# Masked cross attention followed by a normalised feed-forward layer with LoRA

A Trainium2 kernel in raw Bass, and a series of changes to it. Each change is traced through the code, then its result is given.

The fast path runs 128 attention steps, each covering one 128-row query tile and four heads, plus twelve closing slots; every engine walks the same slot list in its own program. TensorE makes scores and projections into PSUM banks, the Vector engine takes maxima and normalises, the Scalar engine takes exponentials, Pool splits probabilities into high and low halves, and SP transposes those halves by DMA and moves tiles. Projection and tail items rotate through three PSUM banks, `p_item` (the last tile's `w` item claims one but accumulates in `p_last`), counted by `item_made`, `item_hi` and `item_done`. The buffers `probs`, `p_half` and `pT` rotate by two, three and four. Order between engines comes from semaphore counts, most of them computed from the step or item number.

## The inputs

The reference program's inputs, by name, type and shape:

~~~text
x: float32 [8, 512, 256]
ctx_1024: float32 [8, 1024, 256]
mask_1x1xSxS2_bk1: bool [1, 1, 512, 1024]
L0_xattn_w_q: float32 [256, 1024]
L0_xattn_w_k: float32 [256, 1024]
L0_xattn_w_v: float32 [256, 1024]
L0_xattn_w_o: float32 [1024, 256]
L0_ffn_kernel: float32 [256, 256]
L0_ffn_bias: float32 [256]
L0_ffn_a: float32 [256, 16]
L0_ffn_b: float32 [16, 256]
~~~

## The kernel

This version passes the check below. Parts that the changes do not touch are left out, as marked.

~~~python
import concourse.bass as bass
from concourse import mybir
from contextlib import ExitStack
fp32 = mybir.dt.float32
fp16 = mybir.dt.float16
i32 = mybir.dt.int32
u8 = mybir.dt.uint8
ALU = mybir.AluOpType
ACT = mybir.ActivationFunctionType
AX = mybir.AxisListType
P = 128
EPS = 1e-5
QMAX = 7.0
ROUND = 1.5 * 2.0 ** 23
LOWEST = -3.0e38
MASKED = -1.0e30
WINDOW = 160
REST = WINDOW - P
GROUP = P // REST
WS = 64.0
def xattn_ffn(nc, x, ctx_in, mask, w_q, w_k, w_v, w_o, kern, bias, lora_a, lora_b, out):
    B, S, D = x.shape
    K = ctx_in.shape[1]
    HD = w_q.shape[1]
    DH = 64
    H = HD // DH
    R = lora_a.shape[1]
    ST, KT, DT, HT = S // P, K // P, D // P, HD // P
    NG = H // GROUP
    PV_BEHIND, HALF_BUFS, TURN_BUFS = 3, 3, 4
    SCALE = DH ** -0.5
    F_EXP = SCALE / (WS * WS)
# ... lines 33 to 40 left out
    with es:
        def sb(name, shape, dt=fp32):
            return es.enter_context(nc.sbuf_tensor(name, shape, dt))
        def sem(name):
            return es.enter_context(nc.semaphore(name))
# ... lines 46 to 63 left out
        ARENA = 186 * 1024
        arena = sb("arena", [P, ARENA // 4])
        class Layout:
            def __init__(self):
                self.at = 0
# ... lines 69 to 180 left out
        KEEP, REST_KEEP, REST_ROW, LEAD, SHORT = 11, 12, 13, 14, 15
        ps_a = es.enter_context(nc.psum_tensor("ps_a", [P, 2, 1024], fp32))
        gp_s = ps_a
        ps_b = [es.enter_context(nc.psum_tensor(f"ps_b{i}", [P, 512], fp32)) for i in range(4)]
        gp_t = ps_b[0:2]
        gp_o, gp_w = ps_b[2], ps_b[3]
        p_scores = [ps_a[:, i, :].rearrange("p (i n) -> p i n", i=2) for i in range(2)]
        p_max = [p_scores[i][:, 0, 2 * WINDOW:2 * WINDOW + GROUP] for i in range(2)]
        p_out = ps_b[0]
        p_lora, p_bias = ps_b[0], ps_a[:, 1, 512:1024]
        p_item = ps_b[1:4]
        p_last = ps_a[:, 0, 0:D]
        p_max_row, p_max_all = ps_a[0:1, 1, 0:P], ps_a[:, 1, 256:257]
        ident_made = sem("ident_made")
        consts_made = sem("consts_made")
        w_loaded = sem("w_loaded")
        ffn_loaded = sem("ffn_loaded")
        mask_loaded = sem("mask_loaded")
# ... lines 199 to 262 left out
        item_done = sem("item_done")
        scored = sem("scored")
        max_made = sem("max_made")
        exp_made = sem("exp_made")
        p_hi_made = sem("p_hi_made")
        p_lo_made = sem("p_lo_made")
        turned = [sem(f"turned{i}") for i in range(TURN_BUFS)]
        pv_made = sem("pv_made")
        attn_made = sem("attn_made")
        res_loaded = [sem(f"res_loaded{i}") for i in range(2)]
        t_var_made = sem("t_var_made")
        t_pow_made = sem("t_pow_made")
        t_rstd_made = sem("t_rstd_made")
# ... lines 276 to 280 left out
        ITEMS = []
# ... lines 282 to 294 left out
        NI = len(ITEMS)
        assert NI % 2 == 0
        NU = ST * H
        TAIL = 5
        def item_evacuation(eng, kind, i, j, src, copy, scale_copy):
            if kind == "xT":
                return copy(g_xT[:, i, :], src[:, :])
# ... lines 302 to 307 left out
            n = 512 // DH
            return copy(g_v[:, i, j * n:(j + 1) * n, 0:DH], src[:, :].rearrange("p (h d) -> p h d", h=n))
        NS = ST * NG
        NT = B * ST
        LAST = B * NS
        SLOTS = LAST + 3 * NG
        LANES = 3
        QUADS = B // GROUP
        PROJ = [["c", "x0"], [], ["x1"], ["k0", "k1"],
                ["k2", "k3"], [], ["q0"], ["q1"],
                ["q2", "q3"], [], ["q4"], ["q5"],
                ["q6", "q7"], [], ["v0"], ["v1"]]
        QUAD_ITEMS = {5: "h", 7: "r0", 11: "r1"}
        FIRST_PROJ = [["c", "x0"], ["x1"], ["k0", "k1"], ["k2"],
                      ["k3", "q0"], ["q1"], ["q2"], ["q3", "q4"],
                      ["q5"], [], ["q6"], ["q7", "v0"],
                      ["v1"], [], [], []]
        DEEP = 4
        LATE = [[("n", 3)], [("w", 2)], [("f", 3), ("o0", 1)], [("o1", 1)]]
        END_LATE = {LAST + 1: [("w", NT - 2), ("o0", NT - 1)], LAST + 2: [("f", NT - 3)], LAST + 3: [("o1", NT - 1)],
                    LAST + 4: [("w", NT - 1)], LAST + 5: [("n", NT - 2)], LAST + 7: [("f", NT - 2), ("n", NT - 1)],
                    LAST + 9: [("f", NT - 1)]}
        K_TILES = 2
        AHEAD = ["x0", "x1"] + [f"q{i}" for i in range(6)]
        ALL_PROJ = AHEAD + ["h", "c", "q6", "k0", "q7", "k1", "k2", "k3", "v0", "v1", "r0", "r1"]
        SPLIT = ("o0", "o1", "n")
        def slot_items(k):
            proj = list((FIRST_PROJ if k < NS else PROJ)[k % NS]) if k < LAST - NS else []
            if k % (NS * GROUP) // NS == 2 and k < LAST - GROUP * NS and k % NS in QUAD_ITEMS:
                proj.append(QUAD_ITEMS[k % NS])
            late = [(name, k // NG - back) for name, back in LATE[k % NG] if 0 <= k // NG - back < NT]
            return proj, END_LATE.get(k, []) if k > LAST else late
        items_at, hi_at = [len(ALL_PROJ)], [len(ALL_PROJ)]
        for k in range(SLOTS):
            proj, late = slot_items(k)
            assert len(proj) + len(late) <= LANES
            items_at.append(items_at[k] + len(proj) + len(late))
            hi_at.append(hi_at[k] + len(proj) + sum(name in SPLIT for name, _ in late))
# ... lines 346 to 352 left out
            def before(self):
                return Slot(self.k - 1)
            def bank(self, i):
                return (items_at[self.k] + i) % LANES
            def item(self, i, more=0):
                return items_at[self.k] + i + more
            def hi_item(self, i, more=0):
                return hi_at[self.k] + i + more
        def end_item(name, tile):
            k = next(k for k in END_LATE if (name, tile) in END_LATE[k])
            return items_at[k] + END_LATE[k].index((name, tile)) + 1
        class Start:
            k, batch, par, proj = -1, -1, 1, ALL_PROJ
            def item(self, i, more=0):
                return i + more
            hi_item = item
            def bank(self, i):
                return i % LANES
        W_ORDER = (0, 1, 2, 3)
        def split_low(eng, i):
            eng.wait_ge(scaled, W_ORDER.index(i) + 1)
            eng.tensor_tensor(w_lo[i], raw_w[i], w_hi[i], ALU.subtract).then_inc(split_lo[i], 1)
        def split_query_low(eng, part):
            def cols(w):
                return w.rearrange("p (t n) -> p t n", t=DT)[:, :, part * HD // 2:(part + 1) * HD // 2]
            eng.wait_ge(scaled, 1)
            eng.tensor_tensor(cols(w_lo[0]), cols(raw_w[0]), cols(w_hi[0]), ALU.subtract).then_inc(split_lo[0], 1)
        def ffn_grid(dve):
            def link(ins, done):
                ins.then_inc(ffn_steps, 1)
                dve.wait_ge(ffn_steps, done)
# ... lines 384 to 388 left out
            def link(ins, done):
                ins.then_inc(ffn_steps, 1)
                dve.wait_ge(ffn_steps, done)
# ... lines 392 to 407 left out
        def fast_sp(sp):
            def turn_probs(k):
                sp.wait_ge(p_lo_made, k + 1)
                if k >= TURN_BUFS:
                    sp.wait_ge(pv_made, k - TURN_BUFS + 1)
                sp.dma_start_transpose(
                    pT[k % TURN_BUFS].rearrange("p i h q -> p (i h) q"),
                    p_half[k % HALF_BUFS].rearrange("p i h q -> p (i h q)")).then_inc(turned[k % TURN_BUFS], 16)
            def rest_values(batch):
                sp.wait_ge(item_done, values_ready(batch))
                if batch >= 2:
                    sp.wait_ge(pv_made, (batch - 1) * NS)
                rows = slice(REST * (batch % GROUP), REST * (batch % GROUP + 1))
                for i, src in enumerate((vs_hi, vs_lo, vs_hi)):
                    sp.dma_start(vr[batch % 2][REST * i:REST * (i + 1)], src[rows]).then_inc(vr_loaded[batch % 2], 16)
            def slot(s):
                if s.k < LAST:
                    turn_probs(s.k)
                if s.k == 0:
                    sp.wait_ge(keep_made, 1)
                    sp.wait_ge(zeros_made, 5)
                    rest_values(0)
                if s.u == 4 and s.batch + 1 < B:
                    rest_values(s.batch + 1)
                if s.u == (4 if s.batch == 0 else 1) and s.norm_ahead:
                    sp.wait_ge(xn_made, ST * (s.batch + 2))
                    sp.dma_start(x_in, x_v[s.batch + 2]).then_inc(x_loaded, 16)
                tile = s.k // NG - 1
                if s.g == 2 and 0 <= tile < NT:
                    if tile >= 2:
                        sp.wait_ge(t_var_made, tile - 1)
                    sp.dma_start(x_res[:, tile % 2], xt_v[tile]).then_inc(res_loaded[tile % 2], 16)
                tile = s.k // NG - 3
                if s.g == 3 and 0 <= tile:
                    sp.wait_ge(out_made, tile + 1)
                    sp.dma_start(outt_v[tile], y[:, tile % 2]).then_inc(out_stored[tile % 2], 16)
            for k in range(SLOTS):
                slot(Slot(k))
            for i in range(2):
                sp.wait_ge(out_stored[i], 16 * (NT // 2 + 1))
        def gather(b):
                nc.gpsimd.indirect_dma_start(
                    out=c_in[b % 2], out_offset=None, in_=ctx_rows,
                    in_offset=bass.IndirectOffsetOnAxis(ap=key_rows[:, b, 0:1], axis=0)) \
                    .then_inc(gathered[b % 2], 16)
        def gather_rest(quad):
                nc.gpsimd.indirect_dma_start(
# ... lines 455 to 457 left out
        def fast_pool(pool):
            def norm(n):
                pool.wait_ge(ln_var_made, n)
                nc.gpsimd.tensor_tensor(ln_rstd, ln_var, neg_half[:, :], ALU.pow).then_inc(ln_pow_made, 1)
                pool.wait_ge(ln_pow_made, n - 1)
                nc.gpsimd.tensor_tensor(ln_shift, ln_minus, ln_rstd, ALU.mult).then_inc(ln_rstd_made, 1)
            def rest_parts(i):
                return p_half[i][:, 2].rearrange("p e (c k) -> p e c k", c=P // REST)
            def split_probs(k):
                pool.wait_ge(exp_made, k + 1)
                if k >= HALF_BUFS:
                    old = k - HALF_BUFS
                    pool.wait_ge(turned[old % TURN_BUFS], 16 * (old // TURN_BUFS + 1))
                main, rest = probs[k % 2][:, :, 0:P], probs[k % 2][:, :, P:WINDOW]
                hi_main, lo_main = p_half[k % HALF_BUFS][:, 0], p_half[k % HALF_BUFS][:, 1]
                rests = rest_parts(k % HALF_BUFS)
                nc.gpsimd.tensor_copy(hi_main, main).then_inc(p_hi_made, 1)
                nc.gpsimd.tensor_copy(rests[:, :, 0:2, :], rest.unsqueeze(2).broadcast_to([P, GROUP, 2, REST])) \
                    .then_inc(p_hi_made, 1)
                pool.wait_ge(p_hi_made, 2 * k + 1)
                nc.gpsimd.tensor_tensor(lo_main, main, hi_main, ALU.subtract)
                pool.wait_ge(p_hi_made, 2 * k + 2)
                nc.gpsimd.tensor_tensor(rests[:, :, 2, :], rest, rests[:, :, 0, :], ALU.subtract).then_inc(p_lo_made, 1)
            gather(1)
            for i in range(HALF_BUFS):
                nc.gpsimd.memset(rest_parts(i)[:, :, 3, :], 0.0)
            split_low(nc.gpsimd, 3)
            norm(2)
            def slot(s):
                if s.k < LAST - 1:
                    split_probs(s.k)
                if s.k == LAST - 2:
                    split_probs(LAST - 1)
                tile = s.k // NG - 2
                if s.g == 2 and 0 <= tile < NT:
                    pool.wait_ge(t_var_made, tile + 1)
                    nc.gpsimd.tensor_tensor(t_rstd, t_var, neg_half[:, 0:1], ALU.pow).then_inc(t_pow_made, 1)
                    pool.wait_ge(t_pow_made, tile + 1)
                    nc.gpsimd.tensor_tensor(t_shift, t_minus, t_rstd, ALU.mult).then_inc(t_rstd_made, 1)
                    nc.gpsimd.tensor_tensor(x1b[tile % 2], x1, bias_all[:, :], ALU.add).then_inc(x1b_made, 1)
                if s.u == 1 and s.norm_ahead:
                    pool.wait_ge(item_made, ALL_PROJ.index("c") + 1 if s.batch == 0 else items_at[s.k - 1 - NS] + 1)
                    gather(s.batch + 2)
                if s.u == 2 and s.batch % GROUP == 1 and s.batch < B - GROUP:
                    pool.wait_ge(item_made, rest_ready(s.batch))
                    gather_rest(s.batch // GROUP + 1)
                if s.u == 11 and s.norm_ahead:
                    norm(s.batch + 3)
            for k in range(SLOTS):
                slot(Slot(k))
        def high(act, i):
            act.wait_ge(raw_loaded[i], 16)
            nc.scalar.activation(w_hi[i], raw_w[i], ACT.Copy, scale=WS).then_inc(split_hi, 1)
        def rescale(act, i):
            act.wait_ge(split_hi, W_ORDER.index(i) + 1)
            nc.scalar.activation(raw_w[i], raw_w[i], ACT.Copy, scale=WS).then_inc(scaled, 1)
        def fast_act(act):
            def item(s, i, name):
                par = 1 - s.par
                kind, j = name[0], int(name[1:] or 0)
                act.wait_ge(item_made, s.item(i, 1))
                bank = p_item[s.bank(i)]
                if kind == "c":
                    own = slice(REST * ((s.batch + 1) % GROUP), REST * ((s.batch + 1) % GROUP + 1))
                    ins = nc.scalar.activation(cT_hi[:, :, 0:P], bank[:, 0:D].rearrange("p (d k) -> p d k", d=DT),
                                               ACT.Copy)
                    act.wait_ge(item_done, rest_ready(s.batch + 1))
                    nc.scalar.activation(cT_hi[:, :, P:WINDOW], rT_hi[:, :, own], ACT.Copy)
                    ins = nc.scalar.activation(cT_lo[:, :, P:WINDOW], rT_lo[:, :, own], ACT.Copy)
                elif kind == "h":
                    ins = nc.scalar.activation(rT_hi, bank[:, 0:D].rearrange("p (d k) -> p d k", d=DT), ACT.Copy)
                elif kind == "x":
                    ins = nc.scalar.activation(xT_hi[:, j, :], bank[:, :], ACT.Copy)
                elif kind == "k":
                    a, z = K_TILES * j, K_TILES * (j + 1)
                    ins = nc.scalar.activation(
                        f_k[par][:, 0, a:z, :],
                        bank[:, 0:(z - a) * WINDOW].rearrange("p (m k) -> p m k", m=z - a), ACT.Copy)
                elif kind == "v":
                    n = H // 2
                    ins = nc.scalar.activation(v_hi[par][:, n * j:n * (j + 1), 0:DH],
                                               bank[:, :].rearrange("p (h d) -> p h d", h=n), ACT.Copy,
                                               scale=span[:, KEEP:KEEP + 1])
                elif kind == "r":
                    n = H // 2
                    if s.k >= 0:
                        for i in range(2):
                            act.wait_ge(vr_loaded[i], 16 * 3 * ((s.batch + 2) // 2))
                    ins = nc.scalar.activation(vs_hi[:, n * j:n * (j + 1), 0:DH],
                                               bank[:, :].rearrange("p (h d) -> p h d", h=n), ACT.Copy,
                                               scale=span[:, REST_KEEP:REST_KEEP + 1])
                else:
                    ins = nc.scalar.activation(f_q[par][:, 0, j, :], bank[:, :], ACT.Copy)
                ins.then_inc(item_hi, 1)
            def exps(k):
                act.wait_ge(max_made, k + 1)
                if k >= 2:
                    act.wait_ge(p_lo_made, k - 1)
                for h in range(GROUP):
                    ins = nc.scalar.activation(probs[k % 2][:, h, :],
                                               p_scores[k % 2][:, h % 2, h // 2 * WINDOW:(h // 2 + 1) * WINDOW],
                                               ACT.Exp, bias=neg_max[k % 2][:, h:h + 1], scale=F_EXP)
                ins.then_inc(exp_made, 1)
            def norm_apply(t, n):
                act.wait_ge(ln_rstd_made, n)
                nc.scalar.activation(xn[:, t, :], x_in[:, t, :], ACT.Identity, bias=ln_shift[:, t:t + 1],
                                     scale=ln_rstd[:, t:t + 1]).then_inc(xn_made, 1)
            def tail_item(s, i, name):
                act.wait_ge(item_made, s.item(i, 1))
                bank = p_item[s.bank(i)]
                if name == "n":
                    ins = nc.scalar.activation(x2T_hi.rearrange("p t q -> p (t q)"), bank[:, 0:D], ACT.Copy)
                else:
                    m = slice(HT // 2 * int(name[1]), HT // 2 * (int(name[1]) + 1))
                    ins = nc.scalar.activation(oT_hi[:, m, :].rearrange("p t q -> p (t q)"), bank[:, :], ACT.Copy)
                ins.then_inc(item_hi, 1)
            s = Start()
            for i, name in enumerate(ALL_PROJ):
# ... lines 576 to 588 left out
                if name in ("v1", "r1"):
# ... lines 590 to 592 left out
                    exps(2 + half)
            def slot(s):
                for name, tile in s.late:
                    if name == "n":
                        act.wait_ge(t_rstd_made, tile + 1)
                        nc.scalar.activation(x2, x1, ACT.Identity, bias=t_shift[:, :], scale=t_rstd[:, :]) \
                            .then_inc(x2_made, 1)
                if DEEP - 1 <= s.k < LAST - 1:
                    exps(s.k + 1)
                if s.k == 4:
                    act.wait_ge(ffn_made, 1)
                    nc.scalar.activation(f_ffn_hi, ffn_w[:, :, :], ACT.Copy).then_inc(split_hi, 1)
                for i, name in enumerate(s.proj):
                    item(s, i, name)
                for i, (name, _) in enumerate(s.late):
                    if name in SPLIT:
                        tail_item(s, len(s.proj) + i, name)
                if s.norm_ahead and s.u >= NS - ST:
                    norm_apply(s.u - (NS - ST), s.batch + 3)
            for k in range(SLOTS):
                slot(Slot(k))
        def fast_dve(dve):
            links = [0]
            def link(ins):
                links[0] += 1
                ins.then_inc(f_chain, 1)
                dve.wait_ge(f_chain, links[0])
# ... lines 620 to 627 left out
            def norm_var():
                nc.vector.memset(wait_slot[:, :], 0.0)
                for t in range(ST):
                    ins = nc.vector.bn_aggr(ln_mv[:, t, :], ln_stats[:, t, :])
                link(ins)
                nc.vector.tensor_scalar(ln_minus, ln_mv[:, :, 0], -1.0, None, ALU.mult)
                nc.vector.tensor_scalar(ln_var, ln_mv[:, :, 1], EPS, None, ALU.add).then_inc(ln_var_made, 1)
            def item(s, i, name):
                par = 1 - s.par
                kind, j = name[0], int(name[1:] or 0)
                dve.wait_ge(item_hi, s.hi_item(i, 1))
                bank = p_item[s.bank(i)]
                if kind == "c":
                    ins = nc.vector.tensor_tensor(cT_lo[:, :, 0:P], bank[:, 0:D].rearrange("p (d k) -> p d k", d=DT),
                                                  cT_hi[:, :, 0:P], ALU.subtract)
                elif kind == "h":
                    ins = nc.vector.tensor_tensor(rT_lo, bank[:, 0:D].rearrange("p (d k) -> p d k", d=DT), rT_hi,
                                                  ALU.subtract)
                elif kind == "x":
                    ins = nc.vector.tensor_tensor(xT_lo[:, j, :], bank[:, :], xT_hi[:, j, :], ALU.subtract)
                elif kind == "k":
                    a, z = K_TILES * j, K_TILES * (j + 1)
                    ins = nc.vector.tensor_tensor(
                        f_k[par][:, 1, a:z, :],
                        bank[:, 0:(z - a) * WINDOW].rearrange("p (m k) -> p m k", m=z - a),
                        f_k[par][:, 0, a:z, :], ALU.subtract)
                elif kind == "v":
                    n = H // 2
                    ins = nc.vector.scalar_tensor_tensor(
                        out=v_lo[par][:, n * j:n * (j + 1), 0:DH], in0=bank[:, :].rearrange("p (h d) -> p h d", h=n),
                        scalar=span[:, KEEP:KEEP + 1], in1=v_hi[par][:, n * j:n * (j + 1), 0:DH], op0=ALU.mult,
                        op1=ALU.subtract)
                elif kind == "r":
                    n = H // 2
                    ins = nc.vector.scalar_tensor_tensor(
                        out=vs_lo[:, n * j:n * (j + 1), 0:DH], in0=bank[:, :].rearrange("p (h d) -> p h d", h=n),
                        scalar=span[:, REST_KEEP:REST_KEEP + 1], in1=vs_hi[:, n * j:n * (j + 1), 0:DH], op0=ALU.mult,
                        op1=ALU.subtract)
                else:
                    ins = nc.vector.tensor_tensor(f_q[par][:, 1, j, :], bank[:, :], f_q[par][:, 0, j, :],
                                                  ALU.subtract)
                ins.then_inc(item_done, 1)
            def maxima(k):
                dve.wait_ge(scored, k + 1)
# ... lines 672 to 688 left out
                if name == "c":
                    for t in range(ST):
                        norm_stats(t, 32)
                if name == "k0":
                    norm_var()
            def tail_item(s, i, name, tile):
                bank = p_last if (name, tile) == ("w", NT - 1) else p_item[s.bank(i)]
                if name in SPLIT:
                    split_before = sum(other in SPLIT for other, _ in s.late[:i - len(s.proj)])
                    dve.wait_ge(item_hi, s.hi_item(len(s.proj) + split_before, 1))
                else:
                    dve.wait_ge(item_made, s.item(i, 1))
                if name[0] == "o":
                    m = slice(HT // 2 * int(name[1]), HT // 2 * (int(name[1]) + 1))
                    nc.vector.tensor_tensor(oT_lo[:, m, :].rearrange("p t q -> p (t q)"), bank[:, :],
                                            oT_hi[:, m, :].rearrange("p t q -> p (t q)"), ALU.subtract) \
                        .then_inc(item_done, 1)
                elif name == "n":
                    nc.vector.tensor_tensor(x2T_lo.rearrange("p t q -> p (t q)"), bank[:, 0:D],
                                            x2T_hi.rearrange("p t q -> p (t q)"), ALU.subtract).then_inc(item_done, 1)
                elif name == "w":
                    dve.wait_ge(res_loaded[tile % 2], 16 * (tile // 2 + 1))
                    if tile == NT - 1:
                        dve.wait_ge(x2_made, tile)
                    if tile >= 1:
                        dve.wait_ge(x1b_made, tile)
                    nc.vector.scalar_tensor_tensor(out=x1, in0=bank[:, 0:D], scalar=1.0 / (WS * WS),
                                                   in1=x_res[:, tile % 2], op0=ALU.mult, op1=ALU.add) \
                        .then_inc(item_done, 1)
                    dve.wait_ge(item_done, s.item(i, 1))
                    link(nc.vector.bn_stats(t_stats, x1))
                    nc.vector.memset(wait_slot[:, :], 0.0)
                    link(nc.vector.bn_aggr(t_mv, t_stats))
                    nc.vector.tensor_scalar(t_minus, t_mv[:, 0:1], -1.0, None, ALU.mult)
                    nc.vector.tensor_scalar(t_var, t_mv[:, 1:2], EPS, None, ALU.add).then_inc(t_var_made, 1)
                else:
                    dve.wait_ge(x1b_made, tile + 1)
                    dve.wait_ge(out_stored[tile % 2], 16 * (tile // 2 + 1))
                    nc.vector.tensor_tensor(y[:, tile % 2], bank[:, 0:D], x1b[tile % 2], ALU.add).then_inc(out_made, 1)
                    dve.wait_ge(out_made, tile + 1)
                    dve.sem_inc(item_done, 1)
            def normalise(k):
                    out_bank = p_out[:, 0:GROUP * (DH + 1)].rearrange("p (h d) -> p h d", h=GROUP)
                    dve.wait_ge(pv_made, k + 1)
                    link(nc.vector.reciprocal(inv_sum[k % 2], out_bank[:, :, DH]))
                    nc.vector.tensor_tensor(
                        attn[k // NG % 2][:, k % NG * GROUP * DH:(k % NG + 1) * GROUP * DH]
                        .rearrange("p (h d) -> p h d", h=GROUP),
                        out_bank[:, :, 0:DH], inv_sum[k % 2].unsqueeze(2).broadcast_to([P, GROUP, DH]), ALU.mult) \
                        .then_inc(attn_made, 1)
            def slot(s):
                if 0 <= s.k - PV_BEHIND - 1 < LAST - 1:
                    normalise(s.k - PV_BEHIND - 1)
                b = s.before() if s.k >= 1 else None
                first = 1
                if b:
                    for i, name in enumerate(b.proj[:first]):
                        item(b, i, name)
                if DEEP - 1 <= s.k < LAST - 1:
                    maxima(s.k + 1)
                if s.k == 1:
                    ffn_grid(dve)
                if s.k == 3:
                    ffn_weights(dve)
                if s.k == 5:
                    dve.wait_ge(split_hi, 5)
                    nc.vector.tensor_tensor(f_ffn_lo, ffn_w[:, :, :], f_ffn_hi, ALU.subtract).then_inc(ffn_split, 1)
                if b:
                    for i, name in enumerate(b.proj[first:]):
                        item(b, first + i, name)
                    for i, (name, tile) in enumerate(b.late):
                        if (name, tile) == ("o0", NT - 1):
                            normalise(LAST - 1)
                        tail_item(b, len(b.proj) + i, name, tile)
                if s.norm_ahead and s.u in (9, 10):
                    for t in range(ST // 2 * (s.u - 9), ST // 2 * (s.u - 8)):
                        norm_stats(t, 16 * (s.batch + 3))
                if s.norm_ahead and s.u == 11:
                    norm_var()
            for k in range(SLOTS):
                slot(Slot(k))
        def fast_pe(pe):
            def wt(i, half):
                return (w_hi, w_lo)[half][i].rearrange("p (t n) -> p t n", t=HT if i == 3 else DT)
            def halves(dst, terms, first=True, last=True):
                n = 3 * len(terms)
                for j, (a_hi, a_lo, b_hi, b_lo) in enumerate(terms):
# ... lines 776 to 779 left out
            def claim(s, i):
                if s.k >= 0 or i >= LANES:
                    pe.wait_ge(item_done, s.item(i, 1 - LANES))
                return p_item[s.bank(i)]
            def item(s, i, name):
                kind, j = name[0], int(name[1:] or 0)
                bank = claim(s, i)
                if kind == "c":
                    b = s.batch + 1
                    pe.wait_ge(gathered[b % 2], 16 * (b // 2 + 1))
                    for d in range(DT):
                        mm = nc.tensor.transpose(bank[:, d * P:(d + 1) * P], c_in[b % 2][:, d * P:(d + 1) * P],
                                                 ident[:, :])
                elif kind == "h":
                    pe.wait_ge(rest_gathered, 16 * ((s.batch + 2) // GROUP + 1))
                    for d in range(DT):
                        mm = nc.tensor.transpose(bank[:, d * P:(d + 1) * P], c_rest[:, d * P:(d + 1) * P], ident[:, :])
                elif kind == "x":
                    pe.wait_ge(xn_made, ST * (s.batch + 2))
                    for t in range(ST):
                        mm = nc.tensor.transpose(bank[:, t * P:(t + 1) * P], xn[:, t, j * P:(j + 1) * P], ident[:, :])
                elif kind == "k":
                    a, z = K_TILES * j, K_TILES * (j + 1)
                    for m in range(a, z):
                        cols = slice(m * P, (m + 1) * P)
                        mm = halves(bank[:, (m - a) * WINDOW:(m - a + 1) * WINDOW],
                                    [(wt(1, 0)[:, d, cols], wt(1, 1)[:, d, cols], cT_hi[:, d, :],
                                      cT_lo[:, d, :]) for d in range(DT)])
                elif kind == "q":
                    cols = slice(j * P, (j + 1) * P)
                    mm = halves(bank[:, :], [(wt(0, 0)[:, d, cols], wt(0, 1)[:, d, cols], xT_hi[:, d, :],
                                              xT_lo[:, d, :]) for d in range(DT)])
                else:
                    high, low = (cT_hi, cT_lo) if kind == "v" else (rT_hi, rT_lo)
                    cols = slice(j * 512, (j + 1) * 512)
                    mm = halves(bank[:, :], [(high[:, d, 0:P], low[:, d, 0:P], wt(2, 0)[:, d, cols],
                                              wt(2, 1)[:, d, cols]) for d in range(DT)])
                mm.then_inc(item_made, 1)
# ... lines 818 to 823 left out
            def scores(k):
                par, t, grp = k // NS % 2, k % NS // NG, k % NG
                if t == 0:
                    pe.wait_ge(item_done, queries_done(k // NS, grp))
                if k >= 2:
                    pe.wait_ge(exp_made, k - 1)
                elif k == 1:
                    pe.wait_ge(bias_copied, 1)
# ... lines 832 to 842 left out
            def weighted_values(k):
                par, grp = k // NS % 2, k % NG
                pe.wait_ge(turned[k % TURN_BUFS], 16 * (k // TURN_BUFS + 1))
                if k == 0:
                    pe.wait_ge(lora_copied, 1)
                if k % NS == 0:
                    pe.wait_ge(vr_loaded[par], 16 * 3 * (k // NS // 2 + 1))
                if k >= 1:
                    pe.wait_ge(attn_made, k)
# ... lines 852 to 859 left out
            for i, name in enumerate(ALL_PROJ):
# ... lines 861 to 864 left out
                if name == "k0":
                    pe.wait_ge(item_done, ALL_PROJ.index("c") + 1)
                item(start, i, name)
                if name == "k1":
# ... lines 869 to 871 left out
                if name == "v0":
                    scores(2)
                if name == "r0":
                    scores(3)
            pe.wait_ge(keep_made, 1)
            pe.wait_ge(zeros_made, 5)
            def last_product(half):
                return halves(p_last, [(oT_hi[:, m, :], oT_lo[:, m, :], wt(3, 0)[:, m, :], wt(3, 1)[:, m, :])
                                       for m in range(HT // 2 * half, HT // 2 * (half + 1))],
                              first=half == 0, last=half == 1)
            def tail_item(s, i, name, tile):
                bank = claim(s, i)
                if name[0] == "o":
                    pe.wait_ge(attn_made, NG * tile + (2 if name == "o0" else 4))
                    for m in range(HT // 2):
                        c = int(name[1]) * HT // 2 + m
                        mm = nc.tensor.transpose(bank[:, m * P:(m + 1) * P],
                                                 attn[tile % 2][:, c * P:(c + 1) * P], ident[:, :])
                elif (name, tile) == ("w", NT - 1):
                    pe.wait_ge(item_done, end_item("o1", tile))
                    mm = last_product(1)
                elif name == "w":
                    if tile == 0:
                        pe.wait_ge(split_lo[3], 1)
                    pe.wait_ge(item_done, items_at[s.k - 1])
                    mm = halves(bank[:, 0:D], [(oT_hi[:, m, :], oT_lo[:, m, :], wt(3, 0)[:, m, :],
                                                wt(3, 1)[:, m, :]) for m in range(HT)])
                elif name == "n":
                    pe.wait_ge(x2_made, tile + 1)
                    for d in range(DT):
                        mm = nc.tensor.transpose(bank[:, d * P:(d + 1) * P], x2[:, d * P:(d + 1) * P], ident[:, :])
                else:
                    if tile == 0:
                        pe.wait_ge(ffn_split, 1)
                    pe.wait_ge(item_done, items_at[s.k - 1])
                    mm = halves(bank[:, 0:D], [(x2T_hi[:, d, :], x2T_lo[:, d, :], f_ffn_hi[:, d, :],
                                                f_ffn_lo[:, d, :]) for d in range(DT)])
                mm.then_inc(item_made, 1)
            def slot(s):
                if DEEP - 2 <= s.k < LAST - 2:
                    scores(s.k + 2)
                if 0 <= s.k - PV_BEHIND < LAST:
                    weighted_values(s.k - PV_BEHIND)
                for i, name in enumerate(s.proj):
                    item(s, i, name)
                for i, (name, tile) in enumerate(s.late):
                    tail_item(s, len(s.proj) + i, name, tile)
                if s.k == LAST + 3:
                    pe.wait_ge(item_done, end_item("o0", NT - 1))
                    pe.wait_ge(exp_made, LAST - 1)
                    last_product(0)
            for k in range(SLOTS):
                slot(Slot(k))
        def after_setup(eng):
            for i in range(4):
                eng.wait_ge(raw_loaded[i], 16)
            eng.wait_ge(x_loaded, 32)
            eng.wait_ge(scaled, 3)
            eng.wait_ge(split_lo[0], 2)
            eng.wait_ge(split_lo[1], 1)
            eng.wait_ge(split_lo[2], 1)
            eng.wait_ge(zeros_made, 5)
            eng.wait_ge(gathered[0], 16)
            eng.wait_ge(rest_gathered, 16)
            eng.wait_ge(item_hi, len(AHEAD))
            eng.wait_ge(lora_copied, 1)
            eng.wait_ge(bias_copied, 1)
            eng.wait_ge(ffn_made, 1)
            eng.wait_ge(xn_made, ST)
        def general_sp(sp):
            after_setup(sp)
# ... lines 943 to 951 left out
            for i in range(2):
                sp.wait_ge(y_stored[i], 16 * (B * ST // 2 + 1))
        def general_pool(pool):
            after_setup(pool)
            nc.gpsimd.memset(g_v[:, :, :, DH:DH + 1], 1.0).then_inc(g_ones, 1)
            with pool.Fori(0, B) as b:
                pool.wait_ge(g_var, b * (ST + 1) + 1)
                nc.gpsimd.tensor_tensor(rstd[:, :], var_eps[:, :], neg_half[:, :], ALU.pow).then_inc(g_rstd, 1)
                for t in range(ST):
                    pool.wait_ge(g_var, b * (ST + 1) + (t + 2))
                    nc.gpsimd.tensor_tensor(rstd[:, 0:1], var_eps[:, 0:1], neg_half[:, 0:1],
                                            ALU.pow).then_inc(g_rstd, 1)
                    pool.wait_ge(g_x1_made, b * ST + (t + 1))
                    nc.gpsimd.tensor_tensor(g_x1b[:, :], g_x1[:, :], bias_all[:, :], ALU.add).then_inc(g_x1b_made, 1)
        def general_act(act):
# ... lines 967 to 969 left out
            with act.Fori(0, B) as b:
# ... lines 971 to 977 left out
                for u in range(NU):
# ... lines 979 to 982 left out
                    nc.scalar.activation(g_pT[:, KT // 2:KT, :].rearrange("p t q -> p (t q)"), gp_t[1][:, :],
                                         ACT.Copy).then_inc(g_pT_act, 1)
        def general_dve(dve):
            ffn_grid(dve)
# ... lines 987 to 997 left out
            LINKS = ST + 1 + NU + ST * 2
# ... lines 999 to 1077 left out
        def general_pe(pe):
# ... lines 1079 to 1088 left out
            with pe.Fori(0, B) as b:
                for n, (kind, i, j) in enumerate(ITEMS):
                    dst = gp_t[n % 2]
                    pe.wait_ge(g_item_dve if n % 2 == 0 else g_item_act, b * (NI // 2) + (n // 2 + 1))
                    if kind == "xT":
                        for t in range(ST):
# ... lines 1095 to 1130 left out
                for u in range(NU):
# ... lines 1132 to 1146 left out
                    if u % H == H - 1:
# ... lines 1148 to 1174 left out
                        mm.then_inc(g_tail_made, 1)
        def path(eng, fast, general):
            eng.wait_ge(setup_done, 1)
            with eng.If(eng.value_load(flag[0:1, 0:1], min_val=0, max_val=1)):
                fast(eng)
# ... lines 1180 to 1191 left out
        @block.gpsimd
        def _(pool):
            nc.gpsimd.memset(ident[:, :], 0.0).then_inc(ident_made, 1)
            pool.wait_ge(ident_made, 1)
            nc.gpsimd.affine_select(out=ident[:, :], in_=ident[:, :], compare_op=ALU.not_equal, fill=1.0, base=0,
                                    pattern=[[-1, P]], channel_multiplier=1).then_inc(ident_made, 1)
# ... lines 1198 to 1206 left out
            nc.gpsimd.iota(span[:, SLOT:SLOT + 1], pattern=[[0, 1]], base=0, channel_multiplier=1,
                           allow_small_or_imprecise_dtypes=True).then_inc(consts_made, 1)
            pool.wait_ge(consts_made, 7)
            for par in range(2):
                nc.gpsimd.memset(vr[par][REST * (GROUP - 1):P], 0.0).then_inc(zeros_made, 1)
            pool.wait_ge(zeros_made, 2)
            for par in range(2):
                nc.gpsimd.memset(v_lo[par][:, :, DH], 0.0).then_inc(zeros_made, 1)
            nc.gpsimd.memset(vs_lo[:, :, DH], 0.0).then_inc(zeros_made, 1)
            pool.wait_ge(consts_made, 7)
            pool.wait_ge(ln_var_made, 1)
            nc.gpsimd.tensor_tensor(ln_rstd, ln_var, neg_half[:, :], ALU.pow).then_inc(ln_rstd_made, 1)
            split_query_low(nc.gpsimd, 0)
            split_query_low(nc.gpsimd, 1)
            pool.wait_ge(rows_made, 1)
            gather(0)
            split_low(nc.gpsimd, 1)
            pool.wait_ge(rows_made, 2)
            gather_rest(0)
            split_low(nc.gpsimd, 2)
            path(pool, fast_pool, general_pool)
        @block.scalar
        def _(act):
# ... lines 1230 to 1234 left out
            for t in range(ST - 1, ST):
                nc.scalar.activation(mask_h[:, t, :], mask_u8[:, t, :], ACT.Copy).then_inc(mask_cast, 1)
            def query_high(j):
                i = ALL_PROJ.index(f"q{j}")
                act.wait_ge(item_made, i + 1)
                nc.scalar.activation(f_q[0][:, 0, j, :], p_item[i % LANES][:, :], ACT.Copy).then_inc(item_hi, 1)
            act.wait_ge(consts_made, 7)
            nc.scalar.activation(key_end, key_no, ACT.Copy, scale=-0.125)
            nc.scalar.activation(key_left, key_left, ACT.Copy, scale=-0.125).then_inc(keys_scaled, 1)
            high(act, 0)
            act.wait_ge(aT_made, 1)
# ... lines 1246 to 1286 left out
            def col(i):
                return span[:, i:i + 1]
# ... lines 1289 to 1400 left out
_INS = ['x', 'ctx_1024', 'mask_1x1xSxS2_bk1', 'L0_xattn_w_q', 'L0_xattn_w_k', 'L0_xattn_w_v', 'L0_xattn_w_o',
        'L0_ffn_kernel', 'L0_ffn_bias', 'L0_ffn_a', 'L0_ffn_b']
_OUTS = [((8, 512, 256), 'float32')]
def kernel(**inputs):
# ... lines 1405 to 1410 left out
    for name in _INS:
        a = _np.ascontiguousarray(inputs[name])
        arrays[f"in_{name}_dram"] = a
        args.append(nc.dram_tensor(f"in_{name}_dram", a.shape, _mybir.dt.from_np(a.dtype), kind="ExternalInput").ap())
    for i, (shape, dtype) in enumerate(_OUTS):
        dt = _mybir.dt.from_np(_np.dtype(dtype))
        args.append(nc.dram_tensor(f"out_{i}_dram", shape, dt, kind="ExternalOutput").ap())
# ... lines 1418 to 1422 left out
~~~

## The check

Each version is built for the chip and then run in the instruction-level simulator with its race detector on. The run must end, and the outputs must be finite and agree with the reference within bounds. A version can fail by a data race (a PSUM bank conflict among them), a semaphore race, a deadlock, NaN or inf, wrong values, a read of memory that it has not written, or a refusal by the build. The simulator fills memory that was never written with NaN and refuses most reads of bytes that still belong to an earlier tile.

## Change 1, to the kernel above

~~~diff
--- before.py
+++ after.py
@@ -266,6 +266,7 @@
         exp_made = sem("exp_made")
         p_hi_made = sem("p_hi_made")
         p_lo_made = sem("p_lo_made")
+        rest_hi_made = sem("rest_hi_made")
         turned = [sem(f"turned{i}") for i in range(TURN_BUFS)]
         pv_made = sem("pv_made")
         attn_made = sem("attn_made")
@@ -324,9 +325,6 @@
                       ["v1"], [], [], []]
         DEEP = 4
         LATE = [[("n", 3)], [("w", 2)], [("f", 3), ("o0", 1)], [("o1", 1)]]
-        END_LATE = {LAST + 1: [("w", NT - 2), ("o0", NT - 1)], LAST + 2: [("f", NT - 3)], LAST + 3: [("o1", NT - 1)],
-                    LAST + 4: [("w", NT - 1)], LAST + 5: [("n", NT - 2)], LAST + 7: [("f", NT - 2), ("n", NT - 1)],
-                    LAST + 9: [("f", NT - 1)]}
         K_TILES = 2
         AHEAD = ["x0", "x1"] + [f"q{i}" for i in range(6)]
         ALL_PROJ = AHEAD + ["h", "c", "q6", "k0", "q7", "k1", "k2", "k3", "v0", "v1", "r0", "r1"]
@@ -336,7 +334,7 @@
             if k % (NS * GROUP) // NS == 2 and k < LAST - GROUP * NS and k % NS in QUAD_ITEMS:
                 proj.append(QUAD_ITEMS[k % NS])
             late = [(name, k // NG - back) for name, back in LATE[k % NG] if 0 <= k // NG - back < NT]
-            return proj, END_LATE.get(k, []) if k > LAST else late
+            return proj, late
         items_at, hi_at = [len(ALL_PROJ)], [len(ALL_PROJ)]
         for k in range(SLOTS):
             proj, late = slot_items(k)
@@ -358,9 +356,6 @@
                 return items_at[self.k] + i + more
             def hi_item(self, i, more=0):
                 return hi_at[self.k] + i + more
-        def end_item(name, tile):
-            k = next(k for k in END_LATE if (name, tile) in END_LATE[k])
-            return items_at[k] + END_LATE[k].index((name, tile)) + 1
         class Start:
             k, batch, par, proj = -1, -1, 1, ALL_PROJ
             def item(self, i, more=0):
@@ -692,7 +687,7 @@
                 if name == "k0":
                     norm_var()
             def tail_item(s, i, name, tile):
-                bank = p_last if (name, tile) == ("w", NT - 1) else p_item[s.bank(i)]
+                bank = p_item[s.bank(i)]
                 if name in SPLIT:
                     split_before = sum(other in SPLIT for other, _ in s.late[:i - len(s.proj)])
                     dve.wait_ge(item_hi, s.hi_item(len(s.proj) + split_before, 1))
@@ -708,8 +703,6 @@
                                             x2T_hi.rearrange("p t q -> p (t q)"), ALU.subtract).then_inc(item_done, 1)
                 elif name == "w":
                     dve.wait_ge(res_loaded[tile % 2], 16 * (tile // 2 + 1))
-                    if tile == NT - 1:
-                        dve.wait_ge(x2_made, tile)
                     if tile >= 1:
                         dve.wait_ge(x1b_made, tile)
                     nc.vector.scalar_tensor_tensor(out=x1, in0=bank[:, 0:D], scalar=1.0 / (WS * WS),
@@ -727,7 +720,9 @@
                     nc.vector.tensor_tensor(y[:, tile % 2], bank[:, 0:D], x1b[tile % 2], ALU.add).then_inc(out_made, 1)
                     dve.wait_ge(out_made, tile + 1)
                     dve.sem_inc(item_done, 1)
-            def normalise(k):
+            def slot(s):
+                k = s.k - PV_BEHIND - 1
+                if 0 <= k < LAST:
                     out_bank = p_out[:, 0:GROUP * (DH + 1)].rearrange("p (h d) -> p h d", h=GROUP)
                     dve.wait_ge(pv_made, k + 1)
                     link(nc.vector.reciprocal(inv_sum[k % 2], out_bank[:, :, DH]))
@@ -736,9 +731,6 @@
                         .rearrange("p (h d) -> p h d", h=GROUP),
                         out_bank[:, :, 0:DH], inv_sum[k % 2].unsqueeze(2).broadcast_to([P, GROUP, DH]), ALU.mult) \
                         .then_inc(attn_made, 1)
-            def slot(s):
-                if 0 <= s.k - PV_BEHIND - 1 < LAST - 1:
-                    normalise(s.k - PV_BEHIND - 1)
                 b = s.before() if s.k >= 1 else None
                 first = 1
                 if b:
@@ -757,8 +749,6 @@
                     for i, name in enumerate(b.proj[first:]):
                         item(b, first + i, name)
                     for i, (name, tile) in enumerate(b.late):
-                        if (name, tile) == ("o0", NT - 1):
-                            normalise(LAST - 1)
                         tail_item(b, len(b.proj) + i, name, tile)
                 if s.norm_ahead and s.u in (9, 10):
                     for t in range(ST // 2 * (s.u - 9), ST // 2 * (s.u - 8)):
@@ -875,10 +865,6 @@
                     scores(3)
             pe.wait_ge(keep_made, 1)
             pe.wait_ge(zeros_made, 5)
-            def last_product(half):
-                return halves(p_last, [(oT_hi[:, m, :], oT_lo[:, m, :], wt(3, 0)[:, m, :], wt(3, 1)[:, m, :])
-                                       for m in range(HT // 2 * half, HT // 2 * (half + 1))],
-                              first=half == 0, last=half == 1)
             def tail_item(s, i, name, tile):
                 bank = claim(s, i)
                 if name[0] == "o":
@@ -887,9 +873,6 @@
                         c = int(name[1]) * HT // 2 + m
                         mm = nc.tensor.transpose(bank[:, m * P:(m + 1) * P],
                                                  attn[tile % 2][:, c * P:(c + 1) * P], ident[:, :])
-                elif (name, tile) == ("w", NT - 1):
-                    pe.wait_ge(item_done, end_item("o1", tile))
-                    mm = last_product(1)
                 elif name == "w":
                     if tile == 0:
                         pe.wait_ge(split_lo[3], 1)
@@ -916,10 +899,6 @@
                     item(s, i, name)
                 for i, (name, tile) in enumerate(s.late):
                     tail_item(s, len(s.proj) + i, name, tile)
-                if s.k == LAST + 3:
-                    pe.wait_ge(item_done, end_item("o0", NT - 1))
-                    pe.wait_ge(exp_made, LAST - 1)
-                    last_product(0)
             for k in range(SLOTS):
                 slot(Slot(k))
         def after_setup(eng):
~~~

The change removes `END_LATE`, `last_product` and the special handling of the last `w` tile, schedules closing slots from `LATE`, folds `normalise` into `slot`, and declares `rest_hi_made`. Two things are to be checked: whether `x1` is overwritten for the last tile only after `x2` has been computed from it, and whether every closing item falls within `SLOTS` with its `attn_made` and `item_done` waits satisfiable.

In the closing slots `("n", 3)` puts the `n` item of tile 30 in slot 132, and `("w", 2)` puts the `w` item of tile 31 in slot 133. TensorE waits for `x2_made` at 31 before the `n` transposes, and the `w` matmuls follow on that queue. The Trainium skill's page "TensorE: Matmul & The Clock Gate" states that matmuls start and complete in program order. The Vector engine waits for this `w` item's `item_made` before it writes `x1`, so `x2` for tile 30 is already computed. `x1b_made` at 31 covers Pool's read.

`SLOTS` is 140. The last item, `f` of tile 31, stands in slot 138, and the Vector engine handles it in slot 139. Normalisation runs for `k` 0 to 127 in slots 4 to 131, so `attn_made` reaches 128. The `o1` item of tile 31, in slot 131, needs 128, and the Vector engine supplies it first in its slot 131. The last `w` needs `items_at[132]` and the last `f` `items_at[137]`, both filled by earlier slots.

Verdict: it passes the check.

Result: the version passed the check.

## Change 2, on top of change 1

~~~diff
--- before.py
+++ after.py
@@ -189,7 +189,6 @@
         p_out = ps_b[0]
         p_lora, p_bias = ps_b[0], ps_a[:, 1, 512:1024]
         p_item = ps_b[1:4]
-        p_last = ps_a[:, 0, 0:D]
         p_max_row, p_max_all = ps_a[0:1, 1, 0:P], ps_a[:, 1, 256:257]
         ident_made = sem("ident_made")
         consts_made = sem("consts_made")
@@ -266,7 +265,6 @@
         exp_made = sem("exp_made")
         p_hi_made = sem("p_hi_made")
         p_lo_made = sem("p_lo_made")
-        rest_hi_made = sem("rest_hi_made")
         turned = [sem(f"turned{i}") for i in range(TURN_BUFS)]
         pv_made = sem("pv_made")
         attn_made = sem("attn_made")
@@ -703,6 +701,8 @@
                                             x2T_hi.rearrange("p t q -> p (t q)"), ALU.subtract).then_inc(item_done, 1)
                 elif name == "w":
                     dve.wait_ge(res_loaded[tile % 2], 16 * (tile // 2 + 1))
+                    if tile == NT - 1:
+                        dve.wait_ge(x2_made, tile)
                     if tile >= 1:
                         dve.wait_ge(x1b_made, tile)
                     nc.vector.scalar_tensor_tensor(out=x1, in0=bank[:, 0:D], scalar=1.0 / (WS * WS),
~~~

The change deletes the names `p_last` and `rest_hi_made` and makes the Vector engine wait on `x2_made` before the last tile's `w` item writes `x1`. Two things are to be checked: whether `x2_made` can reach `NT - 1` without depending on that same `w` item, and whether no remaining code refers to `p_last` or `rest_hi_made`.

The added wait acts at tile 31 and asks for `x2_made` at 31. The Scalar engine increments it once per `n` item, and `n` of tile 30, the thirty-first, stands in slot 132 behind `act.wait_ge(t_rstd_made, tile + 1)`. Pool supplies that count in its slot 130, once `t_var_made` is 31. That value comes from the `w` item of tile 30, placed in slot 129 and handled by the Vector engine in its slot 130. The waiting item is `w` of tile 31, placed in slot 133 and handled in Vector slot 134. The chain ends four Vector slots earlier and never returns to the waiting item.

In the printed kernel `p_last` is used by the Vector `tail_item` and by `last_product`. The version it starts from reads `bank = p_item[s.bank(i)]` and has no `last_product`, so only the definition was left. `rest_hi_made` was declared there without any wait or increment; `split_probs` counts on `p_hi_made`. Deleting both definitions leaves no use behind.

Verdict: it passes the check.

Result: the version passed the check.

## Change 3, to the kernel above

~~~diff
--- before.py
+++ after.py
@@ -266,6 +266,7 @@
         exp_made = sem("exp_made")
         p_hi_made = sem("p_hi_made")
         p_lo_made = sem("p_lo_made")
+        rest_hi_made = sem("rest_hi_made")
         turned = [sem(f"turned{i}") for i in range(TURN_BUFS)]
         pv_made = sem("pv_made")
         attn_made = sem("attn_made")
@@ -311,6 +312,7 @@
         NT = B * ST
         LAST = B * NS
         SLOTS = LAST + 3 * NG
+        ACT_RESTS = LAST - NS
         LANES = 3
         QUADS = B // GROUP
         PROJ = [["c", "x0"], [], ["x1"], ["k0", "k1"],
@@ -445,6 +447,15 @@
                 slot(Slot(k))
             for i in range(2):
                 sp.wait_ge(out_stored[i], 16 * (NT // 2 + 1))
+        def rest_parts(i):
+            return p_half[i][:, 2].rearrange("p e (c k) -> p e c k", c=P // REST)
+        def rest_twice(k):
+            return (rest_parts(k % HALF_BUFS)[:, :, 0:2, :],
+                    probs[k % 2][:, :, P:WINDOW].unsqueeze(2).broadcast_to([P, GROUP, 2, REST]))
+        def half_free(eng, k):
+            if k >= HALF_BUFS:
+                old = k - HALF_BUFS
+                eng.wait_ge(turned[old % TURN_BUFS], 16 * (old // TURN_BUFS + 1))
         def gather(b):
                 nc.gpsimd.indirect_dma_start(
                     out=c_in[b % 2], out_offset=None, in_=ctx_rows,
@@ -461,22 +472,18 @@
                 nc.gpsimd.tensor_tensor(ln_rstd, ln_var, neg_half[:, :], ALU.pow).then_inc(ln_pow_made, 1)
                 pool.wait_ge(ln_pow_made, n - 1)
                 nc.gpsimd.tensor_tensor(ln_shift, ln_minus, ln_rstd, ALU.mult).then_inc(ln_rstd_made, 1)
-            def rest_parts(i):
-                return p_half[i][:, 2].rearrange("p e (c k) -> p e c k", c=P // REST)
             def split_probs(k):
                 pool.wait_ge(exp_made, k + 1)
-                if k >= HALF_BUFS:
-                    old = k - HALF_BUFS
-                    pool.wait_ge(turned[old % TURN_BUFS], 16 * (old // TURN_BUFS + 1))
+                half_free(pool, k)
                 main, rest = probs[k % 2][:, :, 0:P], probs[k % 2][:, :, P:WINDOW]
                 hi_main, lo_main = p_half[k % HALF_BUFS][:, 0], p_half[k % HALF_BUFS][:, 1]
                 rests = rest_parts(k % HALF_BUFS)
                 nc.gpsimd.tensor_copy(hi_main, main).then_inc(p_hi_made, 1)
-                nc.gpsimd.tensor_copy(rests[:, :, 0:2, :], rest.unsqueeze(2).broadcast_to([P, GROUP, 2, REST])) \
-                    .then_inc(p_hi_made, 1)
-                pool.wait_ge(p_hi_made, 2 * k + 1)
+                if k < ACT_RESTS:
+                    nc.gpsimd.tensor_copy(*rest_twice(k)).then_inc(rest_hi_made, 1)
+                pool.wait_ge(p_hi_made, k + 1)
                 nc.gpsimd.tensor_tensor(lo_main, main, hi_main, ALU.subtract)
-                pool.wait_ge(p_hi_made, 2 * k + 2)
+                pool.wait_ge(rest_hi_made, k + 1)
                 nc.gpsimd.tensor_tensor(rests[:, :, 2, :], rest, rests[:, :, 0, :], ALU.subtract).then_inc(p_lo_made, 1)
             gather(1)
             for i in range(HALF_BUFS):
@@ -558,6 +565,11 @@
                                                p_scores[k % 2][:, h % 2, h // 2 * WINDOW:(h // 2 + 1) * WINDOW],
                                                ACT.Exp, bias=neg_max[k % 2][:, h:h + 1], scale=F_EXP)
                 ins.then_inc(exp_made, 1)
+                if k >= ACT_RESTS:
+                    half_free(act, k)
+                    act.wait_ge(exp_made, k + 1)
+                    act.wait_ge(rest_hi_made, k)
+                    nc.scalar.activation(*rest_twice(k), ACT.Copy).then_inc(rest_hi_made, 1)
             def norm_apply(t, n):
                 act.wait_ge(ln_rstd_made, n)
                 nc.scalar.activation(xn[:, t, :], x_in[:, t, :], ACT.Identity, bias=ln_shift[:, t:t + 1],
~~~

The change moves the copy of the rest columns to the Scalar engine, inside `exps`, for `k >= ACT_RESTS`, and has `split_probs` wait on the new `rest_hi_made`. Two things are to be checked: whether the Scalar engine's waits in `exps` on `turned` and `rest_hi_made` can always be met, and whether its write into `p_half` is ordered against the transpose and the Pool accesses of that buffer.

For `k` from 112 to 127 the Scalar engine runs `exps(k)` in its slot `k - 1`. `half_free(act, k)` waits for the transpose of step `k - 3`, which needs `p_lo_made` at `k - 2` and `pv_made` at `k - 6`. The first comes from Pool's step `k - 3`, whose exponentials and rest copy lie earlier on the Scalar queue or on Pool; the second comes from `weighted_values(k - 7)` in TensorE slot `k - 4`. `act.wait_ge(rest_hi_made, k)` needs the copy of step `k - 1`, Pool's at `k` = 112 and the Scalar engine's own after that. All of these belong to earlier steps, so the waits are met.

`p_half[k % 3]` was last used in step `k - 3`. Its transpose followed Pool's `p_lo_made`, and the Scalar write follows that transpose's `turned`. In step `k` the Scalar engine writes rest parts 0 and 1, while Pool writes planes 0 and 1 and part 2. Pool reads part 0 after `rest_hi_made` is `k + 1` and only then increments `p_lo_made`, for which SP waits. The accesses are ordered.

Verdict: it passes the check.

Result: the version passed the check.
